# A change to a kernel

A Trainium2 kernel in Tile for eight cores. Each change is traced through the code before it is run; then its result is given, and at the end why.

## The reference

~~~python
import numpy as np
import jax
import jax.numpy as jnp
def _softmax(x, axis=-1):
    return jax.nn.softmax(x, axis=axis)
def _gelu(x):
    return jax.nn.gelu(x, approximate=True)
def _silu(x):
    return jax.nn.silu(x)
def _sigmoid(x):
    return jax.nn.sigmoid(x)
def _layernorm(x, axis=-1, eps=1e-05):
    m = jnp.mean(x, axis=axis, keepdims=True)
    v = jnp.var(x, axis=axis, keepdims=True)
    return (x - m) / jnp.sqrt(v + eps)
def _scatter_add(tgt, idx, src, axis=0):
    return tgt.at[idx].add(src)
def _segment_sum(src, seg, n):
    return jax.ops.segment_sum(src, seg, n)
kernel_name = 'mk_prb_d1_jaxref_r4_dbcecd'
def setup_float32(seed: int=0):
    np.random.seed(seed)
    _w = jnp.asarray
    def _L0_attn_setup():
        import jax, jax.numpy as jnp
        import numpy as np
        B, L, D_IN, D_OUT, H, WIN = (1, 512, 256, 256, 16, 64)
        D_H = D_OUT // H
        key = jax.random.key(0)
        ks = jax.random.split(key, 5)
        s = 0.02
        return {'x': jax.random.normal(ks[0], (B, L, D_IN), dtype=jnp.float32), 'Wq': jax.random.normal(ks[1], (D_IN, D_OUT), dtype=jnp.float32) * s, 'Wk': jax.random.normal(ks[2], (D_IN, D_OUT), dtype=jnp.float32) * s, 'Wv': jax.random.normal(ks[3], (D_IN, D_OUT), dtype=jnp.float32) * s, 'Wo': jax.random.normal(ks[4], (D_OUT, D_IN), dtype=jnp.float32) * s}
    _L0_attn_in = _L0_attn_setup()
    def _L0_ffn_setup():
        import jax, jax.numpy as jnp
        import numpy as np
        EPS = 1e-06
        LN_EPS = 1e-05
        def _absmean_core(W):
            gamma = jnp.mean(jnp.abs(W)) + EPS
            Ws = W / gamma
            Wq = jnp.sign(Ws) * jnp.minimum(jnp.round(jnp.abs(Ws)), 1.0)
            return (Wq, gamma)
        @jax.custom_vjp
        def absmean(W):
            return _absmean_core(W)[0]
        def _absmean_fwd(W):
            Wq, gamma = _absmean_core(W)
            return (Wq, gamma)
        def _absmean_bwd(gamma, g):
            return (g / gamma,)
        absmean.defvjp(_absmean_fwd, _absmean_bwd)
        def layernorm(x, w, b, eps=LN_EPS):
            mu = jnp.mean(x, axis=-1, keepdims=True)
            var = jnp.mean((x - mu) ** 2, axis=-1, keepdims=True)
            return (x - mu) * jax.lax.rsqrt(var + eps) * w + b
        key = jax.random.key(0)
        k1, k2, k3 = jax.random.split(key, 3)
        d, h = (256, 1024)
        B, T = (8, 512)
        return {'x': jax.random.normal(k1, (B, T, d), jnp.float32), 'W_fc': jax.random.normal(k2, (h, d), jnp.float32), 'ln_w': jnp.ones((h,), jnp.float32), 'ln_b': jnp.zeros((h,), jnp.float32), 'W_proj': jax.random.normal(k3, (d, h), jnp.float32)}
    _L0_ffn_in = _L0_ffn_setup()
    _d = {'L0_attn_x': _L0_attn_in['x'], 'L0_attn_Wq': _L0_attn_in['Wq'], 'L0_attn_Wk': _L0_attn_in['Wk'], 'L0_attn_Wv': _L0_attn_in['Wv'], 'L0_attn_Wo': _L0_attn_in['Wo'], 'L0_ffn_W_fc': _L0_ffn_in['W_fc'], 'L0_ffn_ln_w': _L0_ffn_in['ln_w'], 'L0_ffn_ln_b': _L0_ffn_in['ln_b'], 'L0_ffn_W_proj': _L0_ffn_in['W_proj']}
    _x0 = _d['L0_attn_x']
    _d['L0_attn_x'] = jax.random.normal(jax.random.fold_in(jax.random.key(0), 1), (8, 512, 256), dtype=_x0.dtype)
    del _x0
    return _d
def reference_float32(L0_attn_x, L0_attn_Wq, L0_attn_Wk, L0_attn_Wv, L0_attn_Wo, L0_ffn_W_fc, L0_ffn_ln_w, L0_ffn_ln_b, L0_ffn_W_proj):
    def _L0_attn_ref(x, Wq, Wk, Wv, Wo):
        import jax, jax.numpy as jnp
        import numpy as np
        B, L, D_IN, D_OUT, H, WIN = (1, 512, 256, 256, 16, 64)
        D_H = D_OUT // H
        Bx, Lx, _ = x.shape
        W = min(WIN, Lx)
        scale = D_H ** (-0.5)
        def split_heads(t):
            return t.reshape(Bx, Lx, H, D_H).transpose(0, 2, 1, 3)
        q = split_heads(x @ Wq)
        k = split_heads(x @ Wk)
        v = split_heads(x @ Wv)
        offsets = jnp.arange(W) - (W - 1)
        idx = jnp.arange(Lx)[:, None] + offsets[None, :]
        invalid = idx < 0
        idx = jnp.clip(idx, 0, Lx - 1)
        k_win = jnp.take(k, idx, axis=2)
        v_win = jnp.take(v, idx, axis=2)
        scores = jnp.einsum('bhld,bhlwd->bhlw', q, k_win) * scale
        scores = jnp.where(invalid[None, None, :, :], -jnp.inf, scores)
        attn = jax.nn.softmax(scores, axis=-1)
        ctx = jnp.einsum('bhlw,bhlwd->bhld', attn, v_win)
        ctx = ctx.transpose(0, 2, 1, 3).reshape(Bx, Lx, D_OUT)
        return ctx @ Wo
    def _L0_ffn_ref(x, W_fc, ln_w, ln_b, W_proj):
        import jax, jax.numpy as jnp
        import numpy as np
        EPS = 1e-06
        LN_EPS = 1e-05
        def _absmean_core(W):
            gamma = jnp.mean(jnp.abs(W)) + EPS
            Ws = W / gamma
            Wq = jnp.sign(Ws) * jnp.minimum(jnp.round(jnp.abs(Ws)), 1.0)
            return (Wq, gamma)
        @jax.custom_vjp
        def absmean(W):
            return _absmean_core(W)[0]
        def _absmean_fwd(W):
            Wq, gamma = _absmean_core(W)
            return (Wq, gamma)
        def _absmean_bwd(gamma, g):
            return (g / gamma,)
        absmean.defvjp(_absmean_fwd, _absmean_bwd)
        def layernorm(x, w, b, eps=LN_EPS):
            mu = jnp.mean(x, axis=-1, keepdims=True)
            var = jnp.mean((x - mu) ** 2, axis=-1, keepdims=True)
            return (x - mu) * jax.lax.rsqrt(var + eps) * w + b
        h = jnp.einsum('btd,hd->bth', x, absmean(W_fc))
        h = jax.nn.gelu(h, approximate=False)
        h = layernorm(h, ln_w, ln_b)
        return jnp.einsum('bth,dh->btd', h, absmean(W_proj))
    x = L0_attn_x
    xn = _layernorm(x, axis=-1)
    x = x + _L0_attn_ref(xn, L0_attn_Wq, L0_attn_Wk, L0_attn_Wv, L0_attn_Wo) + _L0_ffn_ref(xn, L0_ffn_W_fc, L0_ffn_ln_w, L0_ffn_ln_b, L0_ffn_W_proj)
    return x
_drawn_inputs = setup_float32
def setup_float32(seed=0):
    import zlib
    import numpy as np
    out = dict(_drawn_inputs(seed))
    spreads = {'L0_ffn_ln_w': (1.0, 0.2), 'L0_ffn_ln_b': (0.0, 0.1)}
    factors = {'L0_attn_Wq': 8.0, 'L0_attn_Wk': 8.0, 'L0_attn_Wv': 8.0, 'L0_attn_Wo': 8.0}
    for name, (base, spread) in spreads.items():
        noise = np.random.default_rng([zlib.crc32(name.encode()), seed]).standard_normal(out[name].shape)
        drawn = base * np.exp(spread * noise) if base else spread * noise
        out[name] = jnp.asarray(drawn.astype(out[name].dtype))
    for name, factor in factors.items():
        out[name] = (out[name] * factor).astype(out[name].dtype)
    return out
def setup_inputs():
    return {k: jnp.asarray(v).astype(jnp.bfloat16) for k, v in setup_float32(0).items()}
def reference(**inputs):
    out = reference_float32(**{k: v.astype(jnp.float32) for k, v in inputs.items()})
    return jax.tree.map(lambda v: v.astype(jnp.bfloat16), out)
~~~

## The kernel

This version passes the check below.

~~~python
import concourse.bass as bass
import concourse.tile as tile
from concourse import mybir
from concourse.libnrt import (
    PhysicalAddress,
    get_dma_mask_from_physical,
    logical_to_physical_core_id,
)
FP32 = mybir.dt.float32
BF16 = mybir.dt.bfloat16
ALU = mybir.AluOpType
ACTF = mybir.ActivationFunctionType
ENG = mybir.EngineType
ALL8 = ("core_a", "core_b", "hbm")
CHIP = [list(range(8))]
LO, HI = 1e-33, 1e33
def input_shard_spec():
    return {
        "L0_attn_x": (ALL8, None, None),
        "L0_ffn_W_fc": (ALL8, None),
        "L0_ffn_W_proj": (None, ALL8),
        "L0_ffn_ln_w": (ALL8,),
        "L0_ffn_ln_b": (ALL8,),
    }
def _root_of(arm):
    r = arm.logical % 8
    return logical_to_physical_core_id(arm.logical - r, arm.node_id_4, trn_type="TRN2")
def kernel(tc, ins, outs):
    nc = tc.nc
    out = outs[0]
    x = ins["L0_attn_x"]
    with (
        tc.sbuf_pool(name="const", bufs=1) as cp,
        tc.sbuf_pool(name="big", bufs=1) as bp,
        tc.sbuf_pool(name="work", bufs=4) as wp,
        tc.psum_pool(name="psc", bufs=2) as psc,
        tc.psum_pool(name="pmm", bufs=2) as pmm,
        tc.psum_pool(name="ppc", bufs=2) as ppc,
        tc.manual_schedule(engines={ENG.PE, ENG.Activation, ENG.DVE, ENG.Pool, ENG.SP}),
    ):
        x_sb = bp.tile([128, 4, 256], BF16, name="x_sb")
        xv = x[0].rearrange("(t p) d -> p t d", p=128)
        wfc = bp.tile([128, 256], BF16, name="wfc")
        wpj = bp.tile([128, 2, 128], BF16, name="wpj")
        W = {n: bp.tile([128, 2, 256], BF16, name=n) for n in ("Wq", "Wk", "Wv", "Wo")}
        lw2 = cp.tile([128, 2], BF16, name="lw2")
        def load_w(e, n):
            e.dma_start(out=W[n][:], in_=ins["L0_attn_" + n][:, :].rearrange("(c p) n -> p c n", p=128))
        nc.sync.dma_start(out=x_sb[:, 0:1], in_=xv[:, 0:1])
        nc.scalar.dma_start(out=x_sb[:, 1:2], in_=xv[:, 1:2])
        nc.scalar.dma_start(out=x_sb[:, 2:4], in_=xv[:, 2:4])
        nc.sync.dma_start(out=wfc[:], in_=ins["L0_ffn_W_fc"][:, :])
        nc.sync.dma_start(out=wpj[:], in_=ins["L0_ffn_W_proj"][:, :].rearrange("(c p) h -> p c h", p=128))
        load_w(nc.sync, "Wq")
        load_w(nc.sync, "Wk")
        load_w(nc.sync, "Wv")
        nc.sync.dma_start(out=lw2[:, 0:1], in_=ins["L0_ffn_ln_w"][:].unsqueeze(1))
        nc.sync.dma_start(out=lw2[:, 1:2], in_=ins["L0_ffn_ln_b"][:].unsqueeze(1))
        load_w(nc.sync, "Wo")
        wz = cp.tile([128, 512], BF16, name="wz")
        nc.vector.memset(wz[:], 0.0)
        ones = cp.tile([128, 128], BF16, name="ones")
        nc.vector.memset(ones[:], 1.0)
        zm = cp.tile([128, 64], BF16, name="zm")
        nc.vector.memset(zm[:], -20.0)
        hm_a = cp.tile([128, 2, 4], FP32, name="hm_a")
        nc.vector.memset(hm_a[:], 0.25)
        onesf = cp.tile([128, 128], FP32, name="onesf")
        nc.vector.memset(onesf[:], 1.0)
        eps5 = cp.tile([128, 1], FP32, name="eps5")
        nc.vector.memset(eps5[:], 1e-5)
        xnT = bp.tile([128, 2, 512], BF16, name="xnT")
        kT = bp.tile([128, 2, 576], BF16, name="kT")
        nc.vector.memset(kT[:, :, 0:64], 0.0)
        vt = bp.tile([128, 4, 2, 16, 17], BF16, name="vt")
        nc.vector.memset(vt[:, :, 1, :, 16:17], 1.0)
        nc.vector.memset(vt[0:64, 0, 0], 0.0)
        MW = 520
        mine = bp.tile([128, MW], BF16, name="mine")
        nc.vector.memset(mine[:, 512:MW], 1.0 / 1024)
        inv = cp.tile([128, 1], BF16, name="inv")
        nc.vector.memset(inv[:], 1.0 / 1024)
        tot1 = bp.tile([128, 2], FP32, name="tot1")
        tot8 = bp.tile([128, 8, 2], FP32, name="tot8")
        every = bp.tile([128, 8, MW], BF16, name="every")
        recv = [bp.tile([128, 8, 256], BF16, name=f"recv{t}") for t in range(4)]
        mhalf = cp.tile([128, 4], FP32, name="mhalf")
        nc.gpsimd.memset(mhalf[:], -0.5)
        ident = cp.tile([128, 128], BF16, name="ident")
        nc.gpsimd.affine_select(out=ident[:], in_=ones[:], pattern=[[-1, 128]], compare_op=ALU.is_equal,
                                fill=0.0, base=0, channel_multiplier=1)
        hm_b = cp.tile([128, 2, 4], FP32, name="hm_b")
        nc.gpsimd.affine_select(out=hm_b[:], in_=hm_a[:], pattern=[[-64, 2], [-16, 4]], compare_op=ALU.is_ge,
                                fill=0.0, base=0, channel_multiplier=1)
        hm_c = cp.tile([128, 2, 4], FP32, name="hm_c")
        nc.gpsimd.affine_select(out=hm_c[:], in_=hm_b[:], pattern=[[64, 2], [16, 4]], compare_op=ALU.is_ge,
                                fill=0.0, base=15, channel_multiplier=-1)
        mkT = cp.tile([128, 128], BF16, name="mkT")
        for r in range(2):
            p = slice(64 * r, 64 * r + 64)
            nc.gpsimd.affine_select(out=mkT[p, 0:64], in_=zm[p, :], pattern=[[1, 64]], compare_op=ALU.is_ge,
                                    fill=-1e30, base=-1, channel_multiplier=-1)
            nc.gpsimd.affine_select(out=mkT[p, 64:128], in_=zm[p, :], pattern=[[-1, 64]], compare_op=ALU.is_ge,
                                    fill=-1e30, base=0, channel_multiplier=1)
        with tc.collective(replica_groups=CHIP, shared_outs=[tot8[:], every[:]] + [r_[:, 1:8] for r_ in recv], sems=8) as cc:
            junkp = psc.tile([128, 2, 512], FP32, name="junkp", tag="sc")
            for k in range(8):
                nc.tensor.matmul(junkp[:, k % 2], ones[:], wz[:], start=True, stop=True)
            st = wp.tile([128, 4, 6], FP32, name="st")
            mv = wp.tile([128, 4, 2], FP32, name="mv")
            rs = wp.tile([128, 4], FP32, name="rs")
            xn = bp.tile([128, 4, 256], BF16, name="xn")
            hm = cp.tile([128, 4], FP32, name="hm")
            id2 = cp.tile([128, 64], BF16, name="id2")
            asum = wp.tile([128, 2], FP32, name="asum")
            junk = wp.tile([128, 256], BF16, name="junk")
            junk2 = wp.tile([128, 256], BF16, name="junk2")
            def bn(t):
                nc.vector.bn_stats(st[:, t], x_sb[:, t])
            def ag(t):
                nc.vector.bn_aggr(mv[:, t], st[:, t])
            ve = wp.tile([128, 4], FP32, name="ve")
            def rstd(t):
                nc.vector.tensor_scalar(ve[:, t:t + 1], mv[:, t, 1:2], 1e-5, None, ALU.add)
                nc.gpsimd.tensor_tensor(rs[:, t:t + 1], ve[:, t:t + 1], mhalf[:, 0:1], ALU.pow)
            def xnorm(t):
                nc.vector.tensor_scalar(xn[:, t], x_sb[:, t], mv[:, t, 0:1], rs[:, t:t + 1], ALU.subtract, ALU.mult)
            def xtr(t, n=1):
                pxt = pmm.tile([128, n, 2, 128], BF16, name="pxt", tag="mm")
                for k in range(n):
                    for c in range(2):
                        nc.tensor.transpose(pxt[:, k, c], xn[:, t + k, c * 128:(c + 1) * 128], ident[:])
                return pxt
            def xev(t, pxt, n=1):
                nc.scalar.copy(xnT[:, :, 128 * t:128 * (t + n)].rearrange("p c (k m) -> p k c m", m=128), pxt[:])
            nc.scalar.activation(junk[:], wfc[:], ACTF.Abs, accum_out=asum[:, 0:1])
            nc.scalar.activation(junk2[:], wpj[:].rearrange("p c h -> p (c h)"), ACTF.Abs, accum_out=asum[:, 1:2])
            nc.vector.tensor_tensor(hm[:], hm_c[:, 0], hm_c[:, 1], ALU.add)
            nc.vector.tensor_tensor(id2[:], ident[:, 0:64], ident[:, 64:128], ALU.add)
            bn(0)
            ag(0)
            rstd(0)
            bn(1)
            ag(1)
            rstd(1)
            xnorm(0)
            bn(2)
            xnorm(1)
            ag(2)
            rstd(2)
            bn(3)
            ag(3)
            rstd(3)
            xnorm(2)
            qm = bp.tile([128, 2, 8, 4, 64], BF16, name="qm")
            qT = bp.tile([128, 2, 512], BF16, name="qT")
            def proj_mm(w, hf, pool, tag):
                pq = pool.tile([128, 2, 256], FP32, name="p" + w, tag=tag)
                for g in range(2):
                    for c in range(2):
                        nc.tensor.matmul(pq[:, g], W[w][:, c, g * 128:(g + 1) * 128],
                                         xnT[:, c, 256 * hf:256 * hf + 256], start=c == 0, stop=c == 1)
                return pq
            def q_evac(pq, hf):
                nc.scalar.copy(qT[:, :, 256 * hf:256 * hf + 256], pq[:])
            def k_evac(pq, hf):
                nc.scalar.copy(kT[:, :, 64 + 256 * hf:320 + 256 * hf], pq[:])
            def q_mask(t, heads=(0, 1, 2, 3)):
                for i in heads:
                    nc.vector.tensor_scalar(qm[:, :, 2 * t:2 * t + 2, i, :],
                                            qT[:, :, 128 * t:128 * t + 128].rearrange("p g (b q) -> p g b q", q=64),
                                            hm[:, i:i + 1], None, ALU.mult)
            def v_mm(hf, pool, tag):
                pv = pool.tile([128, 2, 256], FP32, name="pv", tag=tag)
                for u in range(2):
                    t = 2 * hf + u
                    for c in range(2):
                        nc.tensor.matmul(pv[:, u], xnT[:, c, 128 * t:128 * t + 128], W["Wv"][:, c, :], start=c == 0, stop=c == 1)
                return pv
            def v_evac(pv, hf):
                ts = slice(2 * hf, 2 * hf + 2)
                (nc.vector.tensor_copy if hf else nc.scalar.copy)(vt[:, ts, 1, :, 0:16], pv[:].rearrange("p u (h d) -> p u h d", d=16))
                n = 2 - hf
                nc.sync.dma_start(out=vt[64:128, ts, 0], in_=vt[0:64, ts, 1])
                nc.sync.dma_start(out=vt[0:64, 2 * hf + 1:2 * hf + 1 + n, 0], in_=vt[64:128, 2 * hf:2 * hf + n, 1])
            def scores(n):
                t, g = divmod(n, 2)
                ps = psc.tile([128, 2, 4, 2, 64], FP32, name="ps", tag="sc")
                rows = [slice(0, 64), slice(64, 128)]
                for r in range(2):
                    nc.tensor.matmul(ps[:, r].rearrange("p i b q -> p (i b q)"), mkT[rows[r], :],
                                     id2[rows[r], :].unsqueeze(1).to_broadcast([64, 8, 64]),
                                     start=True, stop=False, tile_position=(64 * r, 0))
                for bb in range(2):
                    b = 2 * t + bb
                    for r in range(2):
                        nc.tensor.matmul(ps[:, r, :, bb, :], kT[rows[r], g, 64 * b:64 * b + 128], qm[rows[r], g, b],
                                         start=False, stop=bb == 1, tile_position=(64 * r, 0))
                return ps
            def expo(ps):
                pr = wp.tile([128, 8, 128], BF16, name="pr")
                nc.scalar.activation(pr[:].rearrange("p h q -> p (h q)"), ps[:].rearrange("p r i b q -> p (r i b q)"), ACTF.Exp)
                return pr
            pcs_ = {}
            def pvmm(n, pr):
                t, g = divmod(n, 2)
                if t > 0:
                    pc = ppc.tile([128, 8, 2, 17], FP32, name="pcw", tag="pc")
                    pcs_[t, g] = pc
                    for h in range(8):
                        nc.tensor.matmul(pc[:, h], pr[:, h], vt[:, t, :, g * 8 + h, :], start=True, stop=True)
                    return
                if g == 0:
                    pcs_[t] = ppc.tile([128, 2, 8, 17], FP32, name="pc", tag="pc")
                pc = pcs_[t]
                for h in range(8):
                    for bb in range(2):
                        nc.tensor.matmul(pc[64 * bb:64 * bb + 64, g, h, :], pr[:, h, 64 * bb:64 * bb + 64],
                                         vt[:, t, bb, g * 8 + h, :], start=True, stop=True, tile_position=(0, 64 * bb))
            cxs = {}
            cT = bp.tile([128, 4, 2, 128], BF16, name="cT")
            base = bp.tile([128, 4, 256], FP32, name="base")
            base2 = bp.tile([128, 4, 256], FP32, name="base2")
            xb = bp.tile([128, 2, 256], FP32, name="xb")
            rd = bp.tile([128, 4, 2, 8], FP32, name="rd")
            def norm_rd(t):
                nc.vector.reciprocal(rd[:, t], pcs_[t][:, :, :, 16])
            def norm_cx(t):
                cx = wp.tile([128, 2, 8, 16], BF16, name="cx")
                nc.vector.tensor_tensor(cx[:], pcs_[t][:, :, :, 0:16], rd[:, t].unsqueeze(3).to_broadcast([128, 2, 8, 16]), ALU.mult)
                cxs[t] = cx
            def norm(t):
                norm_rd(t)
                norm_cx(t)
            def rd_wide(t, g):
                nc.vector.reciprocal(rd[:, t, g], pcs_[t, g][:, :, 0, 16])
            def cx_wide(t, g):
                if g == 0:
                    cxs[t] = wp.tile([128, 2, 2, 8, 16], BF16, name="cxw")
                nc.vector.tensor_tensor(cxs[t][:, g].rearrange("p b h d -> p h b d"), pcs_[t, g][:, :, :, 0:16],
                                        rd[:, t, g].unsqueeze(2).unsqueeze(3).to_broadcast([128, 8, 2, 16]), ALU.mult)
            def ctr_wide(t, then=lambda: None):
                pt = pmm.tile([128, 2, 2, 64], FP32, name="ptw", tag="mm")
                for g in range(2):
                    for b in range(2):
                        nc.tensor.matmul(pt[:, g, b], cxs[t][:, g, b].rearrange("p h d -> p (h d)"),
                                         ident[:, 64 * b:64 * b + 64], start=True, stop=True)
                then()
                nc.vector.tensor_copy(cT[:, t].rearrange("p g (b q) -> p g b q", q=64), pt[:])
            def ctr(t):
                pt = pmm.tile([128, 2, 128], BF16, name="pt", tag="mm")
                for g in range(2):
                    nc.tensor.transpose(pt[:, g], cxs[t][:, g].rearrange("p h d -> p (h d)"), ident[:])
                nc.vector.tensor_copy(cT[:, t], pt[:])
            def wo(t):
                po = pmm.tile([128, 256], FP32, name="po", tag="mm")
                for c in range(2):
                    nc.tensor.matmul(po[:], cT[:, t, c], W["Wo"][:, c, :], start=c == 0, stop=c == 1)
                if t < 2:
                    nc.vector.tensor_tensor(base[:, t], po[:], x_sb[:, t], ALU.add)
                else:
                    nc.vector.tensor_tensor(base2[:, t], po[:], xb[:, t - 2], ALU.add)
            th = wp.tile([128, 2], FP32, name="th")
            nth = wp.tile([128, 2], FP32, name="nth")
            tern = {}
            ws = (wfc[:], wpj[:].rearrange("p c h -> p (c h)"))
            def thresholds(fill):
                nc.vector.tensor_reduce(th[:], tot8[:].rearrange("p r f -> p f r"), mybir.AxisListType.X, ALU.add)
                fill()
                nc.vector.tensor_scalar(nth[:], th[:], -0.5 / 262144.0, -0.5e-6, ALU.mult, ALU.add)
                nc.vector.tensor_scalar(th[:], th[:], 0.5 / 262144.0, 0.5e-6, ALU.mult, ALU.add)
            def ternary(i, fill):
                tb = wp.tile([128, 256], BF16, name="tb")
                nc.vector.tensor_scalar(tb[:], ws[i], nth[:, i:i + 1], None, ALU.is_lt)
                fill()
                tern[i] = bp.tile([128, 256], BF16, name=f"tern{i}")
                nc.vector.scalar_tensor_tensor(tern[i][:], ws[i], th[:, i:i + 1], tb[:], ALU.is_gt, ALU.subtract)
            def ternary_tr(i):
                pw = pmm.tile([128, 2, 128], BF16, name="pw", tag="mm")
                for c in range(2):
                    nc.tensor.transpose(pw[:, c], tern[i][:, c * 128:(c + 1) * 128], ident[:])
                return pw
            tpT = bp.tile([128, 2, 128], BF16, name="tpT")
            pr = {}
            def proj_t(w, t, pool, tag):
                pq = pool.tile([128, 2, 128], FP32, name="pt" + w, tag=tag)
                for g in range(2):
                    for c in range(2):
                        nc.tensor.matmul(pq[:, g], W[w][:, c, g * 128:(g + 1) * 128],
                                         xnT[:, c, 128 * t:128 * t + 128], start=c == 0, stop=c == 1)
                return pq
            px0 = xtr(0)
            px1 = xtr(1)
            xev(0, px0)
            xev(1, px1)
            pq0 = [proj_t("Wq", 0, ppc, "pc")]
            pk0 = [proj_t("Wk", 0, ppc, "pc")]
            ptot = pmm.tile([128, 2], FP32, name="ptot", tag="mm")
            nc.tensor.matmul(ptot[:], onesf[:], asum[:], start=True, stop=True)
            nc.vector.tensor_copy(tot1[:], ptot[:])
            inc = cc.remote_dma_broadcast_einops(tot8[:], tot1[:], remote_sem=cc.sems[0], repeat="R p f -> S p R f")
            cc.wait_inc(cc.sems[0], inc, acquire=[tot8[:]])
            pq0.append(proj_t("Wq", 1, psc, "sc"))
            pk0.append(proj_t("Wk", 1, psc, "sc"))
            pv0 = v_mm(0, pmm, "mm")
            px2 = xtr(2)
            q0 = [bp.tile([128, 2, 128], BF16, name=f"q0{u}") for u in range(2)]
            def q0_evac(u):
                nc.scalar.copy(q0[u][:], pq0[u][:])
            def k0_evac(u):
                nc.scalar.copy(kT[:, :, 64 + 128 * u:192 + 128 * u], pk0[u][:])
            def q0_mask(u, heads=(0, 1, 2, 3)):
                for i in heads:
                    nc.vector.tensor_scalar(qm[:, :, 2 * u:2 * u + 2, i, :], q0[u][:].rearrange("p g (b q) -> p g b q", q=64),
                                            hm[:, i:i + 1], None, ALU.mult)
            for u in range(2):
                q0_evac(u)
                k0_evac(u)
            q0_mask(0)
            xnorm(3)
            xev(2, px2)
            v_evac(pv0, 0)
            def unit(n):
                pr[n] = expo(scores(n))
            unit(0)
            unit(1)
            px3 = xtr(3)
            thresholds(lambda: q0_mask(1, (0,)))
            q0_mask(1, (1,))
            ternary(1, lambda: nc.vector.tensor_copy(xnT[:, :, 384:512], px3[:, 0]))
            q0_mask(1, (2, 3))
            pv1 = pmm.tile([128, 2, 256], FP32, name="pv", tag="mm")
            pq1 = ppc.tile([128, 2, 256], FP32, name="pq", tag="pc")
            pk1 = ppc.tile([128, 2, 256], FP32, name="pk", tag="pc")
            for u in range(2):
                m = slice(256 + 128 * u, 384 + 128 * u)
                for c in range(2):
                    nc.tensor.matmul(pv1[:, u], xnT[:, c, m], W["Wv"][:, c, :], start=c == 0, stop=c == 1)
                for w, p in (("Wq", pq1), ("Wk", pk1)):
                    for g in range(2):
                        for c in range(2):
                            nc.tensor.matmul(p[:, g, 128 * u:128 * u + 128], W[w][:, c, g * 128:(g + 1) * 128],
                                             xnT[:, c, m], start=c == 0, stop=c == 1)
            q_evac(pq1, 1)
            k_evac(pk1, 1)
            pw1 = ternary_tr(1)
            v_evac(pv1, 1)
            ternary(0, lambda: nc.vector.tensor_copy(tpT[:], pw1[:]))
            unit(2)
            unit(3)
            pbp = pmm.tile([128, 2, 2], FP32, name="pbp", tag="mm")
            for c in range(2):
                nc.tensor.matmul(pbp[:, :, c], tpT[:, c], lw2[:], start=True, stop=True)
            pw0 = ternary_tr(0)
            nc.vector.tensor_scalar(mine[:, 256:512], tpT[:].rearrange("p a b -> p (a b)"), lw2[:, 0:1], None, ALU.mult)
            q_mask(2, (0, 1, 2))
            nc.vector.tensor_copy(mine[:, 513:517], pbp[:].rearrange("p a c -> p (a c)"))
            nc.vector.tensor_copy(mine[:, 0:256], pw0[:].rearrange("p a b -> p (a b)"))
            nc.vector.tensor_tensor(mine[:, 517:519], pbp[:, 0], mine[:, 513:515], ALU.subtract)
            inc = cc.remote_dma_broadcast_einops(every[:], mine[:], remote_sem=cc.sems[1], repeat="R p f -> S p R f")
            cc.wait_inc(cc.sems[1], inc, acquire=[every[:]])
            q_mask(2, (3,))
            pvmm(0, pr[0])
            pvmm(1, pr[1])
            norm(0)
            q_mask(3)
            unit(4)
            unit(5)
            pvmm(2, pr[2])
            pvmm(3, pr[3])
            ctr(0)
            rd_wide(1, 0)
            rd_wide(1, 1)
            cx_wide(1, 0)
            cx_wide(1, 1)
            unit(6)
            wo(0)
            unit(7)
            pvmm(4, pr[4])
            pvmm(5, pr[5])
            flag = wp.tile([1, 1], mybir.dt.int32, name="flag")
            rdf = rd[:].rearrange("p t g h -> p (t g h)")
            def guard_clamp():
                cl = wp.tile([128, 64], FP32, name="cl")
                nc.vector.tensor_scalar(cl[:], rdf, LO, HI, ALU.max, ALU.min)
                return cl
            def guard_count(cl):
                eq = wp.tile([128, 64], FP32, name="eq")
                cnt = wp.tile([128, 1], FP32, name="cnt")
                nc.vector.scalar_tensor_tensor(eq[:], cl[:], 1.0, rdf, ALU.mult, ALU.is_equal, accum_out=cnt[:])
                return cnt
            def guard_flag(cnt):
                pf = ppc.tile([1, 1], FP32, name="pf", tag="pc")
                nc.tensor.matmul(pf[:], cnt[:], onesf[:, 0:1], start=True, stop=True)
                nc.vector.tensor_copy(flag[:], pf[:])
            def guard_value():
                return nc.values_load(flag[:], engines=[ENG.PE, ENG.DVE, ENG.Pool], min_val=0, max_val=8192,
                                      skip_runtime_bounds_check_because="only compared with 8192, never an address")
            def exact():
                ebase = wp.tile([128, 1], FP32, name="ebase")
                fm = wp.tile([128, 4], FP32, name="fm")
                se = wp.tile([128, 8, 128], FP32, name="se")
                mx = wp.tile([128, 8], FP32, name="mx")
                ee = wp.tile([128, 8, 128], BF16, name="ee")
                pre = wp.tile([128, 8, 128], BF16, name="pre")
                cx = wp.tile([128, 2, 8, 16], BF16, name="cxe")
                qs = wp.tile([128, 2, 2, 4, 64], BF16, name="qs")
                ks = wp.tile([128, 2, 192], BF16, name="ks")
                vs = wp.tile([128, 2, 16, 17], BF16, name="vs")
                ct = wp.tile([128, 2, 128], BF16, name="ct")
                rows = [slice(0, 64), slice(64, 128)]
                fa = ppc.tile([128, 512], FP32, name="fa", tag="pc")
                pc = ppc.tile([128, 2, 8, 17], FP32, name="pce", tag="pc")
                sc4 = fa[:].rearrange("p (i k) -> p i k", k=128)
                tp8 = fa[:].bitcast(BF16).rearrange("p (h k) -> p h k", k=128)
                flat = "p h k -> p (h k)"
                sem = tc.alloc_semaphore("exact")
                over = tc.alloc_semaphore("exact_over")
                tiles = [ebase, fm, se, mx, ee, pre, cx, fa, pc, qs, ks, vs, ct, rd, base, base2, qm, kT, vt, id2, mkT, ident, W["Wo"], x_sb, bc]
                steps = [0]
                per_t = 34
                it = [None]
                def run(e, f, *a):
                    if steps[0] or it[0] is not None:
                        e.wait_ge(sem, steps[0] if it[0] is None else it[0] * per_t + steps[0])
                    f(*a).then_inc(sem, 1)
                    steps[0] += 1
                def vec(f, *a):
                    run(nc.vector, f, *a)
                def pe_scores(g, r):
                    for bb in range(2):
                        q = slice(64 * bb, 64 * bb + 64)
                        pos = (64 * r, 64 * bb)
                        nc.tensor.matmul(sc4[q], id2[rows[r], :], mkT[rows[r], :].unsqueeze(1).to_broadcast([64, 4, 128]),
                                         start=True, stop=False, tile_position=pos)
                        for i in range(4):
                            i_ = nc.tensor.matmul(sc4[q, i], qs[rows[r], g, bb, i],
                                                  ks[rows[r], g, 64 * bb:64 * bb + 128], start=False, stop=i == 3,
                                                  tile_position=pos)
                    return i_
                def pe_tr(srcs):
                    for h, s in enumerate(srcs):
                        i_ = nc.tensor.transpose(tp8[:, h], s, ident[:])
                    return i_
                def pe_pv(g):
                    for h in range(8):
                        for bb in range(2):
                            q = slice(64 * bb, 64 * bb + 64)
                            i_ = nc.tensor.matmul(pc[q, g, h, :], pre[:, h, q], vs[:, bb, g * 8 + h, :],
                                                  start=True, stop=True, tile_position=(0, 64 * bb))
                    return i_
                def pe_wo():
                    for c in range(2):
                        i_ = nc.tensor.matmul(fa[:, 0:256], ct[:, c], W["Wo"][:, c, :], start=c == 0, stop=c == 1)
                    return i_
                with tc.tile_critical(name="exact", done={(over, 1): tiles}):
                    run(nc.gpsimd, nc.gpsimd.memset, ebase[:], 2.718281828459045)
                    vec(nc.vector.memset, fm[:], 0.0)
                    vec(nc.vector.memset, fm[0:64, 0:1], -1e30)
                    with nc.Fori(0, 4, engines=[ENG.PE, ENG.DVE, ENG.Pool]) as t:
                        it[0] = t
                        first = steps[0]
                        one = bass.ds(t, 1)
                        vec(nc.vector.tensor_copy, qs[:], qm[:, :, bass.ds(2 * t, 2)])
                        vec(nc.vector.tensor_copy, ks[:], kT[:, :, bass.ds(128 * t, 192)])
                        vec(nc.vector.tensor_copy, vs[:], vt[:, one].squeeze(1))
                        for g in range(2):
                            for r in range(2):
                                run(nc.tensor, pe_scores, g, r)
                                vec(nc.vector.tensor_copy, se[:, 4 * r:4 * r + 4], sc4)
                            vec(nc.vector.tensor_scalar, se[:, :, 0:64], se[:, :, 0:64], fm[:, bass.ds(t, 1)], None, ALU.add)
                            vec(nc.vector.tensor_reduce, mx[:], se[:], mybir.AxisListType.X, ALU.max)
                            vec(nc.vector.tensor_tensor, se[:], se[:], mx[:].unsqueeze(2).to_broadcast([128, 8, 128]), ALU.subtract)
                            vec(nc.vector.tensor_scalar, se[:], se[:], -87.0, None, ALU.max)
                            run(nc.gpsimd, nc.gpsimd.tensor_tensor, ee[:].rearrange(flat), ebase[:].to_broadcast([128, 1024]),
                                se[:].rearrange(flat), ALU.pow)
                            run(nc.tensor, pe_tr, [ee[:, h] for h in range(8)])
                            vec(nc.vector.tensor_copy, pre[:], tp8)
                            run(nc.tensor, pe_pv, g)
                        rdt = rd[:, bass.ds(t, 1)].squeeze(1)
                        vec(nc.vector.reciprocal, rdt, pc[:, :, :, 16])
                        vec(nc.vector.tensor_tensor, cx[:], pc[:, :, :, 0:16], rdt.unsqueeze(3).to_broadcast([128, 2, 8, 16]), ALU.mult)
                        run(nc.tensor, pe_tr, [cx[:, k].rearrange("p h d -> p (h d)") for k in range(2)])
                        vec(nc.vector.tensor_copy, ct[:], tp8[:, 0:2])
                        run(nc.tensor, pe_wo)
                        vec(nc.vector.tensor_tensor, base[:, one].squeeze(1), fa[:, 0:256], x_sb[:, one].squeeze(1), ALU.add)
                        run(nc.gpsimd, nc.gpsimd.tensor_tensor, base2[:, one].squeeze(1), base[:, one].squeeze(1), bc[:, 0], ALU.add)
                        assert steps[0] - first == per_t, steps[0] - first
                    nc.gpsimd.wait_ge(sem, first + 4 * per_t)
                    nc.gpsimd.memset(ebase[:], 0.0).then_inc(over, 1)
            def ffn1(t):
                ph = psc.tile([128, 8, 128], FP32, name="ph", tag="sc")
                for j in range(8):
                    for c in range(2):
                        nc.tensor.matmul(ph[:, j], every[:, j, c * 128:(c + 1) * 128], xnT[:, c, 128 * t:128 * t + 128],
                                         start=c == 0, stop=c == 1)
                return ph
            def ffn1_half(t, k, pool, tag):
                ph = pool.tile([128, 4, 128], FP32, name="phh", tag=tag)
                for j in range(4):
                    for c in range(2):
                        nc.tensor.matmul(ph[:, j], every[:, 4 * k + j, c * 128:(c + 1) * 128],
                                         xnT[:, c, 128 * t:128 * t + 128], start=c == 0, stop=c == 1)
                return ph
            def gelu(ph):
                gT = wp.tile([128, 8, 128], BF16, name="gT")
                nc.scalar.activation(gT[:].rearrange("p j n -> p (j n)"), ph[:].rearrange("p j n -> p (j n)"), ACTF.Gelu)
                return gT
            def sq(gT):
                g2 = wp.tile([128, 8, 128], BF16, name="g2")
                nc.vector.tensor_tensor(g2[:], gT[:], gT[:], ALU.mult)
                return g2
            def addbias(t):
                if t < 2:
                    nc.gpsimd.tensor_tensor(base2[:, t], base[:, t], bc[:, 0], ALU.add)
                else:
                    nc.gpsimd.tensor_tensor(xb[:, t - 2], x_sb[:, t], bc[:, 0], ALU.add)
            def main_mu(gT, pool, tag, between):
                pg = pool.tile([128, 258], FP32, name="pg", tag=tag)
                for j in range(8):
                    if j == 4:
                        between()
                    nc.tensor.matmul(pg[:, 0:257], gT[:, j], every[:, j, 256:513], start=j == 0, stop=j == 7)
                return pg
            def second(pg, g2):
                for j in range(8):
                    nc.tensor.matmul(pg[:, 257:258], g2[:, j], inv[:], start=j == 0, stop=j == 7)
                return pg[:, 0:256], pg[:, 256:257], pg[:, 257:258]
            def moments(gT, g2):
                pm = ppc.tile([128, 2], FP32, name="pm", tag="pc")
                for k, g_ in enumerate((gT, g2)):
                    for j in range(8):
                        nc.tensor.matmul(pm[:, k:k + 1], g_[:, j], inv[:], start=j == 0, stop=j == 7)
                return pm[:, 0:1], pm[:, 1:2]
            def main2_half(gT, k, pool, tag):
                pg = pool.tile([128, 128], FP32, name="pgh", tag=tag)
                for j in range(8):
                    nc.tensor.matmul(pg[:], gT[:, j], every[:, j, 256 + 128 * k:384 + 128 * k], start=j == 0, stop=j == 7)
                return pg[:]
            def main2(gT, pool=pmm, tag="mm"):
                pg = pool.tile([128, 256], FP32, name="pgm", tag=tag)
                for j in range(8):
                    nc.tensor.matmul(pg[:], gT[:, j], every[:, j, 256:512], start=j == 0, stop=j == 7)
                return pg[:]
            def var(mu, e2):
                m2 = wp.tile([128, 1], FP32, name="m2")
                nc.vector.scalar_tensor_tensor(m2[:], mu, mu, eps5[:], ALU.mult, ALU.subtract)
                va = wp.tile([128, 1], FP32, name="va")
                nc.vector.tensor_scalar(va[:], e2, m2[:], 1e-5, ALU.subtract, ALU.max)
                return va
            def rsq(va):
                rr = wp.tile([128, 1], FP32, name="rr")
                nc.gpsimd.tensor_tensor(rr[:], va[:], mhalf[:, 0:1], ALU.pow)
                return rr
            def stats(mu, e2):
                return rsq(var(mu, e2))
            def center(pg, mu):
                tm = wp.tile([128, 256], FP32, name="tm")
                nc.vector.scalar_tensor_tensor(tm[:], bc[:, 1], mu, pg, ALU.mult, ALU.add)
                return tm
            def fin(t, tm, rr):
                nc.vector.scalar_tensor_tensor(recv[t][:, 0], tm[:], rr[:], base2[:, t], ALU.mult, ALU.add)
            def exchange(tiles, parts, groups, sems):
                for arm in tc.SwitchCoreId([ENG.Pool, ENG.SP], n=256):
                    r = arm.logical % 8
                    root = _root_of(arm)
                    if r:
                        pa_ = PhysicalAddress.from_phys(root, node_id=arm.node_id_4)
                        mask = get_dma_mask_from_physical(int(arm) % 128, root)
                        mine_ = next(i for i, (lo, hi) in enumerate(groups) if lo <= r < hi)
                        for t in tiles:
                            for k in range(parts):
                                h = slice(256 // parts * k, 256 // parts * (k + 1))
                                cc.remote_dma(recv[t][:, r, h], recv[t][:, 0, h], remote_sem=cc.sems[sems[t][mine_]], pid=pa_.pnc,
                                              routing_id=pa_.rid, dma_engine_mask=mask)
                    else:
                        for t in tiles:
                            for i, (lo, hi) in enumerate(groups):
                                tot = 0
                                for k in range(max(lo, 1), hi):
                                    ph_ = logical_to_physical_core_id(arm.logical + k, arm.node_id_4, trn_type="TRN2")
                                    tot += parts * bin(get_dma_mask_from_physical(ph_, root)).count("1")
                                cc.wait_inc(cc.sems[sems[t][i]], tot, acquire=[recv[t][:, max(lo, 1):hi]])
                                nc.sync.dma_start(out=out[lo:hi, t * 128:(t + 1) * 128, :].rearrange("r p d -> p r d"),
                                                  in_=recv[t][:, lo:hi])
            def sq_act(gT):
                g2 = wp.tile([128, 8, 128], BF16, name="g2")
                nc.scalar.activation(g2[:], gT[:], ACTF.Square)
                return g2
            def sq_both(gT):
                g2 = wp.tile([128, 8, 128], BF16, name="g2")
                nc.scalar.activation(g2[:, 0:3], gT[:, 0:3], ACTF.Square)
                nc.vector.tensor_tensor(g2[:, 3:8], gT[:, 3:8], gT[:, 3:8], ALU.mult)
                return g2
            bsum = wp.tile([128, 6], FP32, name="bsum")
            csc = wp.tile([128, 2], FP32, name="csc")
            b16 = wp.tile([128, 6], BF16, name="b16")
            bc = bp.tile([128, 2, 256], FP32, name="bc")
            gT = {}
            g2 = {}
            pg = {}
            mu = {}
            e2 = {}
            rr = {}
            tm = {}
            rd_wide(2, 0)
            nc.vector.tensor_reduce(bsum[:], every[:, :, 513:519].rearrange("p r f -> p f r"), mybir.AxisListType.X, ALU.add)
            rd_wide(2, 1)
            nc.vector.tensor_copy(b16[:, 0:2], bsum[:, 2:4])
            nc.vector.scalar_tensor_tensor(csc[:], bsum[:, 0:2], -1.0, bsum[:, 4:6], ALU.mult, ALU.subtract)
            cx_wide(2, 0)
            nc.vector.tensor_copy(b16[:, 2:4], csc[:])
            cx_wide(2, 1)
            nc.vector.tensor_tensor(b16[:, 4:6], csc[:], b16[:, 2:4], ALU.subtract)
            ctr_wide(1)
            ph = ffn1(0)
            gT[0] = gelu(ph)
            pb = pmm.tile([128, 2, 256], FP32, name="pb", tag="mm")
            for c in range(2):
                nc.tensor.matmul(pb[:, 0, c * 128:(c + 1) * 128], b16[:, c:c + 1].to_broadcast([128, 128]), ident[:],
                                 start=True, stop=True)
            for c in range(2):
                for k in range(2):
                    nc.tensor.matmul(pb[:, 1, c * 128:(c + 1) * 128], b16[:, 2 + 2 * k + c:3 + 2 * k + c].to_broadcast([128, 128]),
                                     ident[:], start=k == 0, stop=k == 1)
            nc.vector.tensor_copy(bc[:], pb[:])
            addbias(2)
            addbias(3)
            addbias(0)
            pvmm(6, pr[6])
            pvmm(7, pr[7])
            rd_wide(3, 0)
            rd_wide(3, 1)
            cl = guard_clamp()
            cx_wide(3, 0)
            cnt = guard_count(cl)
            cx_wide(3, 1)
            wo(1)
            addbias(1)
            g2[0] = sq_act(gT[0])
            ph = ffn1(1)
            gT[1] = gelu(ph)
            ctr_wide(2, lambda: guard_flag(cnt))
            pg0 = main_mu(gT[0], psc, "sc", lambda: ctr_wide(3))
            good = guard_value()
            g2[1] = sq_act(gT[1])
            pg[0], mu[0], e2[0] = second(pg0, g2[0])
            va0 = var(mu[0], e2[0])
            wo(2)
            wo(3)
            with tc.If(good != 8192, preferred_fallthrough_block=False):
                exact()
            rr[0] = rsq(va0)
            tm[0] = center(pg[0], mu[0])
            fin(0, tm[0], rr[0])
            ph = ffn1(2)
            gT[2] = gelu(ph)
            mu[1], e2[1] = moments(gT[1], g2[1])
            rr[1] = stats(mu[1], e2[1])
            pg[1] = main2(gT[1])
            pha = ffn1_half(3, 0, psc, "sc")
            phb = ffn1_half(3, 1, pmm, "mm")
            gT[3] = wp.tile([128, 8, 128], BF16, name="gT")
            g2[3] = wp.tile([128, 8, 128], BF16, name="g2")
            g2[2] = sq_act(gT[2])
            for k, p in enumerate((pha, phb)):
                nc.scalar.activation(gT[3][:, 4 * k:4 * k + 4], p[:], ACTF.Gelu)
            tm[1] = center(pg[1], mu[1])
            fin(1, tm[1], rr[1])
            exchange((0, 1), 1, ((0, 8),), {0: (2,), 1: (3,)})
            mu[2], e2[2] = moments(gT[2], g2[2])
            pg2 = [main2_half(gT[2], k, pmm, "mm") for k in range(2)]
            rr[2] = stats(mu[2], e2[2])
            nc.scalar.activation(g2[3][:, 4:8], gT[3][:, 4:8], ACTF.Square)
            nc.vector.tensor_tensor(g2[3][:, 0:4], gT[3][:, 0:4], gT[3][:, 0:4], ALU.mult)
            mu[3], e2[3] = moments(gT[3], g2[3])
            pga = main2_half(gT[3], 0, psc, "sc")
            pgb = main2_half(gT[3], 1, pmm, "mm")
            tm[2] = wp.tile([128, 256], FP32, name="tm")
            for k in range(2):
                h = slice(128 * k, 128 * k + 128)
                nc.vector.scalar_tensor_tensor(tm[2][:, h], bc[:, 1, h], mu[2], pg2[k], ALU.mult, ALU.add)
            for k in range(2):
                h = slice(128 * k, 128 * k + 128)
                nc.vector.scalar_tensor_tensor(recv[2][:, 0, h], tm[2][:, h], rr[2][:], base2[:, 2, h], ALU.mult, ALU.add)
            m23 = wp.tile([128, 1], FP32, name="m2")
            nc.vector.scalar_tensor_tensor(m23[:], mu[3], mu[3], eps5[:], ALU.mult, ALU.subtract)
            va3 = wp.tile([128, 1], FP32, name="va")
            nc.vector.tensor_scalar(va3[:], e2[3], m23[:], 1e-5, ALU.subtract, ALU.max)
            sd3 = wp.tile([128, 1], FP32, name="sd3")
            nc.scalar.activation(sd3[:], va3[:], ACTF.Sqrt)
            rr[3] = wp.tile([128, 1], FP32, name="rr")
            tm[3] = wp.tile([128, 256], FP32, name="tm")
            nc.vector.scalar_tensor_tensor(tm[3][:, 0:128], bc[:, 1, 0:128], mu[3], pga, ALU.mult, ALU.add)
            nc.vector.reciprocal(rr[3][:], sd3[:])
            nc.vector.scalar_tensor_tensor(tm[3][:, 128:256], bc[:, 1, 128:256], mu[3], pgb, ALU.mult, ALU.add)
            for k in range(2):
                h = slice(128 * k, 128 * k + 128)
                nc.vector.scalar_tensor_tensor(recv[3][:, 0, h], tm[3][:, h], rr[3][:], base2[:, 3, h], ALU.mult, ALU.add)
            exchange((2, 3), 2, ((0, 4), (4, 8)), {2: (4, 5), 3: (6, 7)})
~~~

## The check

Each version is built for the chip and then run in the instruction-level simulator with its race detector on. The run must end, and the outputs must be finite and agree with the reference within bounds. A version can fail by a data race, a semaphore race, a deadlock, NaN or inf, wrong values, a read of memory that it has not written, or a refusal by the build. The simulator fills memory that was never written with NaN and refuses most reads of bytes that still belong to an earlier tile. Tile gives a tile its slot at its first write; tiles of one tag take their slots in the order in which the code first writes them, while other ready work may be reordered; a deadlock over slots is found when the kernel is built. The race detector takes semaphore waits and drains, with what follows from them, as order. Queue order serves between TensorE's matmuls and transposes, except in the row-tile case below; on another engine it does not order a compute instruction's write after an earlier compute instruction's read, whatever the distance. It also counts as data races, when nothing orders them, two engines on one PSUM bank and 32-partition quadrant, reads included; two matmuls from different row tiles of one tiling mode into one bank and quadrant; and two Pool instructions in which different Q7 cores both read or both write the same 16 partitions, the cores being counted from each operand's start partition. A wait on an engine's compute instruction covers its earlier compute instructions. Most reads of SBUF or PSUM bytes last written under another tensor's name are refused, padding included.

## Change 1, to the kernel above

~~~diff
--- before.py
+++ after.py
@@ -165,9 +165,9 @@
                 nc.scalar.copy(qT[:, :, 256 * hf:256 * hf + 256], pq[:])
             def k_evac(pq, hf):
                 nc.scalar.copy(kT[:, :, 64 + 256 * hf:320 + 256 * hf], pq[:])
-            def q_mask(t, heads=(0, 1, 2, 3)):
+            def q_mask(t, heads, e):
                 for i in heads:
-                    nc.vector.tensor_scalar(qm[:, :, 2 * t:2 * t + 2, i, :],
+                    e.tensor_scalar(qm[:, :, 2 * t:2 * t + 2, i, :],
                                             qT[:, :, 128 * t:128 * t + 128].rearrange("p g (b q) -> p g b q", q=64),
                                             hm[:, i:i + 1], None, ALU.mult)
             def v_mm(hf, pool, tag):
@@ -202,36 +202,18 @@
                 nc.scalar.activation(pr[:].rearrange("p h q -> p (h q)"), ps[:].rearrange("p r i b q -> p (r i b q)"), ACTF.Exp)
                 return pr
             pcs_ = {}
-            def pvmm(n, pr):
+            def pvmm(n, pr, pool=ppc, tag="pc"):
                 t, g = divmod(n, 2)
-                if t > 0:
-                    pc = ppc.tile([128, 8, 2, 17], FP32, name="pcw", tag="pc")
-                    pcs_[t, g] = pc
-                    for h in range(8):
-                        nc.tensor.matmul(pc[:, h], pr[:, h], vt[:, t, :, g * 8 + h, :], start=True, stop=True)
-                    return
-                if g == 0:
-                    pcs_[t] = ppc.tile([128, 2, 8, 17], FP32, name="pc", tag="pc")
-                pc = pcs_[t]
+                pc = pool.tile([128, 8, 2, 17], FP32, name="pcw", tag=tag)
+                pcs_[t, g] = pc
                 for h in range(8):
-                    for bb in range(2):
-                        nc.tensor.matmul(pc[64 * bb:64 * bb + 64, g, h, :], pr[:, h, 64 * bb:64 * bb + 64],
-                                         vt[:, t, bb, g * 8 + h, :], start=True, stop=True, tile_position=(0, 64 * bb))
+                    nc.tensor.matmul(pc[:, h], pr[:, h], vt[:, t, :, g * 8 + h, :], start=True, stop=True)
             cxs = {}
             cT = bp.tile([128, 4, 2, 128], BF16, name="cT")
             base = bp.tile([128, 4, 256], FP32, name="base")
             base2 = bp.tile([128, 4, 256], FP32, name="base2")
             xb = bp.tile([128, 2, 256], FP32, name="xb")
             rd = bp.tile([128, 4, 2, 8], FP32, name="rd")
-            def norm_rd(t):
-                nc.vector.reciprocal(rd[:, t], pcs_[t][:, :, :, 16])
-            def norm_cx(t):
-                cx = wp.tile([128, 2, 8, 16], BF16, name="cx")
-                nc.vector.tensor_tensor(cx[:], pcs_[t][:, :, :, 0:16], rd[:, t].unsqueeze(3).to_broadcast([128, 2, 8, 16]), ALU.mult)
-                cxs[t] = cx
-            def norm(t):
-                norm_rd(t)
-                norm_cx(t)
             def rd_wide(t, g):
                 nc.vector.reciprocal(rd[:, t, g], pcs_[t, g][:, :, 0, 16])
             def cx_wide(t, g):
@@ -247,11 +229,6 @@
                                          ident[:, 64 * b:64 * b + 64], start=True, stop=True)
                 then()
                 nc.vector.tensor_copy(cT[:, t].rearrange("p g (b q) -> p g b q", q=64), pt[:])
-            def ctr(t):
-                pt = pmm.tile([128, 2, 128], BF16, name="pt", tag="mm")
-                for g in range(2):
-                    nc.tensor.transpose(pt[:, g], cxs[t][:, g].rearrange("p h d -> p (h d)"), ident[:])
-                nc.vector.tensor_copy(cT[:, t], pt[:])
             def wo(t):
                 po = pmm.tile([128, 256], FP32, name="po", tag="mm")
                 for c in range(2):
@@ -343,6 +320,7 @@
                                              xnT[:, c, m], start=c == 0, stop=c == 1)
             q_evac(pq1, 1)
             k_evac(pk1, 1)
+            q_mask(2, (3,), nc.gpsimd)
             pw1 = ternary_tr(1)
             v_evac(pv1, 1)
             ternary(0, lambda: nc.vector.tensor_copy(tpT[:], pw1[:]))
@@ -353,22 +331,25 @@
                 nc.tensor.matmul(pbp[:, :, c], tpT[:, c], lw2[:], start=True, stop=True)
             pw0 = ternary_tr(0)
             nc.vector.tensor_scalar(mine[:, 256:512], tpT[:].rearrange("p a b -> p (a b)"), lw2[:, 0:1], None, ALU.mult)
-            q_mask(2, (0, 1, 2))
+            q_mask(2, (0, 1, 2), nc.vector)
             nc.vector.tensor_copy(mine[:, 513:517], pbp[:].rearrange("p a c -> p (a c)"))
             nc.vector.tensor_copy(mine[:, 0:256], pw0[:].rearrange("p a b -> p (a b)"))
             nc.vector.tensor_tensor(mine[:, 517:519], pbp[:, 0], mine[:, 513:515], ALU.subtract)
             inc = cc.remote_dma_broadcast_einops(every[:], mine[:], remote_sem=cc.sems[1], repeat="R p f -> S p R f")
             cc.wait_inc(cc.sems[1], inc, acquire=[every[:]])
-            q_mask(2, (3,))
+            q_mask(3, (3,), nc.gpsimd)
             pvmm(0, pr[0])
             pvmm(1, pr[1])
-            norm(0)
-            q_mask(3)
+            for g in range(2):
+                rd_wide(0, g)
+            for g in range(2):
+                cx_wide(0, g)
+            q_mask(3, (0, 1, 2), nc.vector)
             unit(4)
+            pvmm(2, pr[2], pmm, "mm")
             unit(5)
-            pvmm(2, pr[2])
             pvmm(3, pr[3])
-            ctr(0)
+            ctr_wide(0)
             rd_wide(1, 0)
             rd_wide(1, 1)
             cx_wide(1, 0)
~~~

### Trace

1. Hunks in order.
 - `q_mask(t, heads, e)`: the engine becomes an argument. It touches `qm`, `qT` and `hm`, all in SBUF.
 - `pvmm`: the t=0 branch goes, so every t uses the wide tile `[128, 8, 2, 17]`. Pool and tag become arguments.
 - `norm_rd`, `norm_cx`, `norm` and `ctr` go, and tag `cx` with them. `cxw` gains t=0.
 - `q_mask(2, (3,), nc.gpsimd)` is placed after `k_evac(pk1, 1)`.
 - `q_mask(2, (0, 1, 2), nc.vector)` is the old call with an engine.
 - `q_mask(3, (3,), nc.gpsimd)` replaces the late head 3 of t=2. `rd_wide(0, g)` and `cx_wide(0, g)` replace `norm(0)`. Heads 0 to 2 of t=3 stay on Vector. `pvmm(2, pr[2], pmm, "mm")` moves before `unit(5)`, into tag "mm". `ctr_wide(0)` replaces `ctr(0)`.

2. Pool operands. `e.tensor_scalar(qm[...], qT[...], hm[:, i:i + 1], None, ALU.mult)` on Pool reads SBUF bf16 plus an fp32 `[128,1]` scalar and writes SBUF. The Trainium skill (PSUM) bars GpSimd from PSUM only, and `qT` is the evacuated copy, not `pq1`. All three operands start at partition 0, so core k stays on partitions 16k to 16k+15. `hm` is written by Vector from `hm_c`, early. This closes.

3. Is `qT` written before Pool reads it, and does every head of `qm` get written before `unit(4)` to `unit(7)`? `q_evac(pq1, 1)` writes `qT[:, :, 256:512]` on ScalarE and is traced before the Pool call; Tile derives that wait. For t=2, Pool writes i=3 and Vector writes 0, 1, 2, into `qm[:, :, 4:6, i, :]`. For t=3, Pool writes i=3 and Vector 0, 1, 2, into `qm[:, :, 6:8, i, :]`. `unit(4)` and `unit(5)` read blocks 4 and 5; `unit(6)` and `unit(7)` read 6 and 7. All writes are traced before those reads, and the two engines' bytes are disjoint. `qT` is not rewritten afterwards. Closed.

4. Does any call miss the new `q_mask` arguments? The printed calls are four, each with three arguments; `q0_mask` is another function. No caller of `norm` or `ctr` remains: `norm(0)` and `ctr(0)` were the only ones. Closed.

5. PSUM slots of "pc" (2 slots of one bank; a wide tile is 8·2·17·4 = 1088 bytes). Order: `pq1`, `pk1`, pcw(0), pcw(1), pcw(3), pcw(4), pcw(5). pcw(0) and pcw(1) follow the evacuations of `pq1` and `pk1` on ScalarE. pcw(3) needs pcw(0) released, whose last reader is `cx_wide(0, 0)`, traced earlier. pcw(4) needs pcw(1), read last by `cx_wide(0, 1)`. pcw(5) needs pcw(3), read last by `cx_wide(1, 1)`, which precedes `pvmm(5, ...)`. No cycle.

6. Slots of "mm": `pv1`, `pw1`, `pbp`, `pw0`, pcw(2), `ptw`(0), `po`(0). pcw(2) waits for the copy of `pw0` into `mine[:, 0:256]` and `ptw`(0) for the readers of `pbp` (the last is the subtract into `mine[:, 517:519]`); both are earlier Vector work. `po`(0) needs `ptw`(0) free: its last reader, the copy into `cT[:, 0]`, is traced before `wo(0)`, and it depends on nothing after `wo(0)`. The next, `ptw`(1), follows `cx_wide(1, 0)`, the last reader of pcw(2). No cycle.

7. SBUF rings. `pr` has 4 slots: `unit(4)` takes `pr[0]`'s, freed by `pvmm(0)`; `unit(5)` takes `pr[1]`'s; `unit(6)` takes `pr[2]`'s, freed by the earlier `pvmm(2)`. `cxw` is used by t = 0 to 3, four tiles in four slots, where it was three tiles in the same ring. The `cx` ring is gone, so space falls. Closed.

8. Matmul order and banks. The removed t=0 products used `tile_position=(0, 64 * bb)`; the wide ones use all 128 rows and columns, each with `start=True, stop=True` on its own columns h·34 to h·34+33. Nothing accumulates, so clearing the bank's bits loses no data. Vector's reads wait on TensorE. Closed.

9. Are all bytes of `vt[:, 0]` written before the wide read? `vt[0:64, 0, 0]` is memset to 0.0, all 16 heads by 17. `vt[64:128, 0, 0]` comes by DMA from `vt[0:64, 0, 1]`. `vt[:, 0, 1]` has columns 0 to 15 from `v_evac` and column 16 from the memset to 1.0. Everything is written, so no NaN arises here.

10. Values at t=0. Layout: key windows are `kT[rows[r], g, 64 * b:64 * b + 128]` with 64 zero columns in front. For b=0, partitions 0 to 63 are padding and 64 to 127 are keys 0 to 63. For b=1, partitions 0 to 63 are keys 0 to 63 and 64 to 127 are keys 64 to 127. `pr[:, h]` has queries 0 to 63 from b=0 and 64 to 127 from b=1. The wide product is pc[q, h, s, :] = sum over p of pr[p, h, q]·vt[p, 0, s, h, :], for both s for every q. The right slot is s=0 for q below 64 and s=1 above.

11. Numerator. `ctr_wide` multiplies `cxs[t][:, g, b]` by `ident[:, 64 * b:64 * b + 64]`, so it picks queries 0 to 63 from s=0 and 64 to 127 from s=1. The cross terms drop out against zeros, being finite. Correct.

12. Denominator. `rd_wide` reads `pcs_[t, g][:, :, 0, 16]`: slot s=0 for all 128 queries. Is column 16 of slot 0 equal to that of slot 1?
 - For t=1: `vt[64:128, 1, 0]` copies `vt[0:64, 1, 1]`, and `vt[0:64, 1, 0]` copies `vt[64:128, 0, 1]`; column 16 is 1.0 on all partitions in both slots. The sums agree. t = 2 and 3 are alike.
 - For t=0: `nc.vector.memset(vt[0:64, 0, 0], 0.0)` covers column 16 too. Do the DMAs overwrite it? With hf=0, n=2, the second writes `vt[0:64, 1:3, 0]`; with hf=1, n=1, `vt[0:64, 3:4, 0]`. Index 0 is never rewritten. So column 16 of slot 0 is 0 on partitions 0 to 63 and 1 on 64 to 127.
 
 For queries 0 to 63 that is right, since the padding must not count. For queries 64 to 127 the sum takes only keys 64 to 127 and leaves out keys 0 to 63 of the window. The old code read column 16 of the proper bb in `pc[64 * bb:64 * bb + 64, g, h, :]`, so it was right.

13. Size of the effect. Query 64 has window keys 1 to 64. The numerator, slot 1, weighs all 64 keys; the denominator holds only key 64. `cx_wide` multiplies by `rd[:, t, g]` for both slots. With Wq and Wk at std 0.16, a head's scaled scores have std near 2.56²·√16/4, about 6.5, so a dropped first half can be larger by factors of e to the several. Contexts of many queries in 64 to 127 are multiplied by large factors, in every head, on every core's batch.

14. Could the exact path mask it? `guard_clamp` flags only values of `rd` outside 1e-33 to 1e33. The reduced sum stays positive: key q itself is at offset 0 and unmasked, and its term is about exp(score − 20), such as e^-40, giving `rd` near 1e17. All 8192 values compare equal, so `exact()` is skipped. No inf appears; the values are finite and wrong.

15. Does the wrong value reach the output? `cT[:, 0]` feeds `wo(0)`, then `base[:, 0]`, `base2[:, 0]` and `recv[0]`. Nothing rescales it. Rows 64 to 127 of each batch are wrong.

16. Weighing. The Pool masks, slot rings and liveness close. The short denominator for queries 64 to 127 of t=0 is certain on every schedule, and raises no error along the way. The forecast is a run that ends with finite outputs outside the bounds.

Verdict before the run: it gives wrong values (chance of passing: 3 in 100).

### Result

The version gave wrong values.

~~~text
AssertionError: relative error 5.227147e+10 > 2e-2
assert 52271472731.20512 < 0.02
~~~

## Trying a fix

Step 12 found this fault: relative error 5.227147e+10 against 2e-2 fits the denominator `rd_wide` takes from slot 0 at t=0. Queries 64 to 127 need slot 1 there. Setting `vt[0:64, 0, 0]` to 1.0 instead would count padding for queries 0 to 62.

~~~diff
--- before.py
+++ after.py
@@ -216,5 +216,6 @@
             rd = bp.tile([128, 4, 2, 8], FP32, name="rd")
             def rd_wide(t, g):
-                nc.vector.reciprocal(rd[:, t, g], pcs_[t, g][:, :, 0, 16])
+                for s, q in ((0, slice(0, 64)), (1, slice(64, 128))) if t == 0 else ((0, slice(0, 128)),):
+                    nc.vector.reciprocal(rd[q, t, g], pcs_[t, g][q, :, s, 16])
             def cx_wide(t, g):
                 if g == 0:
~~~

At t=0 each half of the queries now divides by the sum over its own window: slot 0 leaves the padding out, slot 1 counts all of its 64 keys. The discarded cross slots stay finite, so the zeros of `ident` still remove them. Two more Vector instructions are issued; they start at partition 64 in input and output and take no new slot. The remaining risk is a race around the changed Vector instructions, and it looks small. Chance of passing: 91 in 100.

The patched version passed the check.

The run confirms that a denominator taken from each half's own slot at t=0 is enough; the patched version was not run on a chip. The patch cures the fault, adds no order beyond what its own operands need, and keeps the wide products and the Pool masks. It gives up the single reciprocal over 128 partitions at t=0, one more instruction per g.

## Why change 1 failed

The rule comes from the code: one denominator may serve two slots only where column 16 of `vt` is alike in both on every partition whose weight is not zero. For t from 1 to 3 it is. At t=0 the removed branch protected the result, as each 64-query half had its own slot's denominator. This is plain arithmetic, so a chip would give wrong values too (not run).

The trace in hindsight. The forecast was right, by the real cause. Step 12 decided it, by tracking who writes column 16 of `vt[:, 0, 0]`; steps 11 and 13 showed the full numerator over it.

Step 15 is false: "Rows 64 to 127 of each batch are wrong". Query 127 has window keys 64 to 127, and `mkT` masks all of its keys 0 to 63, so its denominator is complete; rows 64 to 126 are hit. Step 12's "leaves out keys 0 to 63 of the window" for queries 64 to 127 and step 16's "short denominator for queries 64 to 127" share that bound.

Step 14's e^-40 was an example value, not derived; the result shows that the guard did not rescue the run. The patched version passed with the Pool masks and the slot order of steps 5 to 7 unchanged, so no second fault lay behind the wrong values.

To carry over. When a special first block is folded into a general path that reads one denominator for two slots, check that the ones column is identical in both slots on every partition whose weight is not zero, the zeroed padding included; where it is not, read each half's denominator from its own slot.
